# A change to a kernel

A Trainium2 kernel in raw Bass. Each change is traced through the code before it is run; then its result is given, and at the end why.

## The inputs

The reference program's inputs, by name, type and shape:

~~~text
x: float32 [16, 128, 256]
ctx_512: float32 [16, 128, 64]
L0_xattn_Wq: float32 [256, 256]
L0_xattn_Wkv_expand: float32 [512, 64]
L0_xattn_Wout: float32 [256, 256]
L0_ffn_gate_w: float32 [256, 32]
L0_ffn_w_gate: float32 [32, 256, 96]
L0_ffn_w_up: float32 [32, 256, 96]
L0_ffn_w_down: float32 [32, 96, 256]
~~~

## The kernel

This version passes the check below. Parts that the changes do not touch are left out, as marked.

~~~python
import itertools
from contextlib import ExitStack
import concourse.bass as bass
from concourse import mybir
F32 = mybir.dt.float32
BF16 = mybir.dt.bfloat16
I32 = mybir.dt.int32
ALU = mybir.AluOpType
ACT = mybir.ActivationFunctionType
ET = mybir.EngineType
AX_X = mybir.AxisListType.X
P = 128
NB, D = 16, 256
NH, HD = 16, 16
SEG, DIL = 64, 2
GR = SEG // DIL
NG = P // GR
PAIRS = D // 32
LAT = 64
NE, INTER, TOPK = 32, 96, 8
CAP = 2 * (NB * P * TOPK // NE)
XW = D + 2 * NE
QT = CAP // P
STRIDE = (QT + 1) * P
MAXB = NB * P * TOPK // P + NE
UN = 8
AHEAD = 3
TAB = MAXB + 2 * UN
LEAD = UN - 2
IDLE = 2 * UN + 2
XG_ROWS = NE * STRIDE + IDLE * P
Y_ROWS = NB * P * TOPK
YW = TOPK * D
YB = 10
LAST = (4, 4, 4, 2, 2)
GU = 2 * 2 * INTER
WX = GU + D
FAR = 65536.0
EPS = 1e-5
LOW = -87.3
FIRST_CONST = 4
B_CONST = FIRST_CONST + 23
N_CONST = 49
assert MAXB % UN == 0
class Steps:
    def __init__(self, sem, names):
        self.sem, self.names = sem, names.split()
    def at(self, tile, name):
        return len(self.names) * tile + self.names.index(name) + 1
def there(tile):
    return not isinstance(tile, int) or tile >= 0
ROOT = "veps"
def first_token(g):
    return SEG * (g // DIL) + g % DIL
def build(nc, x, ctx_in, wq, wkv, wout, gate_w, w_gate, w_up, w_down, out):
    stack = ExitStack()
    with stack:
        def sb(name, shape, dt=F32):
            return stack.enter_context(nc.sbuf_tensor(name, shape, dt))
        def sem(name):
            return stack.enter_context(nc.semaphore(name))
        xg = nc.dram_tensor("queues", (XG_ROWS, XW), F32).ap()
        yr = nc.dram_tensor("results", (Y_ROWS, D), F32).ap()
        bank = [stack.enter_context(nc.psum_tensor(f"bank{i}", [P, 512], F32)) for i in range(8)]
# ... lines 65 to 80 left out
        before = sb("before", [P, P], BF16)
# ... lines 82 to 160 left out
        xtT = sb("xtT", [P, 2, 2, P])
        th = sb("th", [P, 2, INTER])
        tg = sb("tg", [P, 2, INTER])
        hg = sb("hg", [P, 2, INTER])
        hT = sb("hT", [INTER, 2, P])
        wcol = sb("wcol", [P, UN, 2], I32)
        ys = sb("ys", [P, UN, D])
# ... lines 168 to 196 left out
        peH = Steps(sem("peH"), "count place table")
        dveH = Steps(sem("dveH"), "took nblk nblkb skipb cum past tp n n2 fe fx tg tw tx")
        peF = {n: sem(f"peF_{n}") for n in ("xT", "gu", "hT", "y")}
        actF = {n: sem(f"actF_{n}") for n in ("xT", "th", "y")}
        dveF = {n: sem(f"dveF_{n}") for n in ("w", "tg", "hg", "hT")}
        drained = sem("drained")
        paired = sem("paired")
# ... lines 204 to 222 left out
        def three_stages(eng, step, tables):
            def at(k, par):
                if isinstance(k, int):
                    step(*(t if 0 <= t < NB else None for t in (k, k - 1, k - 2)), par)
                else:
                    step(k, k - 1, k - 2, par)
# ... lines 229 to 237 left out
        def neighbours(engine, entries, most):
            return nc.values_load_multi_w_load_instructions(
                entries, engines=(engine,), min_val=0, max_val=most,
                skip_runtime_bounds_check_because="the tables hold rows and columns of these arrays only")[1]
        def pad_queues(eng, engine, first, last):
            for e0 in range(first, last, 8):
                rows = neighbours(engine, tab_p[0:1, e0:e0 + 8], NE * STRIDE - P)
                for r in rows:
                    eng.dma_start(xg[bass.ds(r, P), :], zeros[:, :]).then_inc(pad_zero, 16)
        def store(eng, b, first, last):
            for g in range(first, last):
                t0 = first_token(g)
                eng.dma_start(out[b, t0:t0 + DIL * (GR - 1) + 1:DIL, :],
                              fin[GR * g:GR * (g + 1), b % 4, :]).then_inc(stored[b % 4], 16)
        def combined(k):
            return wall[:, k * YW:(k + 1) * YW]
        @block.sync
        def _(sp):
            def load_x(g, b0, b1, s):
                t0 = first_token(g)
                sp.dma_start(xs[GR * g:GR * (g + 1), b0:b1, :],
                             x[b0:b1, t0:t0 + DIL * (GR - 1) + 1:DIL, :].rearrange("b i d -> i b d")
                             ).then_inc(s, 16)
# ... lines 261 to 286 left out
            def load_block(t, s, row):
                sp.dma_start(xt[:, s, :], xg[bass.ds(row, P), :]).then_inc(xt_in[s], 16)
            def rows_of(first):
                return neighbours(ET.SP, tab_x[0:1, bass.ds(first, UN)], XG_ROWS - P)
            for t, row in zip((0, 1), rows_of(0)[LEAD:]):
                load_block(t, t, row)
            for t, row in zip(range(2, UN + 2), rows_of(UN)):
                if t >= UN:
                    sp.wait_ge(peF["xT"], t - UN + 1)
                    sp.wait_ge(dveF["w"], t - UN + 1)
                load_block(t, t % UN, row)
            with sp.Fori(0, rounds) as j:
                rows = rows_of(j * UN + 2 * UN)
                for u in range(UN):
                    t = j * UN + u
                    turned = sp.snap(t + 3)
                    sp.wait_ge(peF["xT"], turned)
                    sp.wait_ge(dveF["w"], turned)
                    load_block(t, (u + 2) % UN, rows[u])
            sp.wait_ge(drained, 1)
            def load_results(b):
                r = b * P * TOPK
                sp.dma_start(combined(b % YB), yr[r:r + P * TOPK, :].rearrange("(p k) d -> p (k d)", k=TOPK)
                             ).then_inc(y_in[b % YB], 16)
# ... lines 311 to 321 left out
        def _(pool):
            n = 0
            def put(op, *args, **kw):
                nonlocal n
                if n:
                    pool.wait_ge(consts, n)
                op(*args, **kw).then_inc(consts, 1)
                n += 1
            def mask_x(a, par):
                if isinstance(a, int) and a in (0, 2):
                    pool.wait_ge(x_in[a // 2], 16 * NG)
                    pool.wait_ge(ctx_loaded[a // 2], 16)
                if there(a - 2):
                    pool.wait_ge(peA.sem, peA.at(a - 2, "o"))
                pool.tensor_tensor(gm[:, par, :], xs[:, bass.ds(a, 1), :].rearrange("p a d -> p (a d)"),
                                   own[:, :], ALU.mult).then_inc(poolA.sem, 1)
                pool.tensor_copy(ct[:, par, 0:LAT], cs[:, bass.ds(a, 1), :].rearrange("p a d -> p (a d)")
                                 ).then_inc(poolA.sem, 1)
# ... lines 340 to 367 left out
            def late_constants():
                put(pool.memset, zeros[:, 0:D + NE], 0.0)
                put(pool.memset, zeros[:, D + NE:XW].bitcast(I32), int(FAR))
                put(pool.memset, onesb[:, :], 1.0)
                put(pool.memset, ones32[:, :], 1.0)
# ... lines 373 to 393 left out
            def root_r(k):
                pool.wait_ge(dveN.sem, dveN.at(k, "vr"))
                pool.tensor_tensor(rz[:, 1:2], ve[:, 1:2], power[:, 1:2], ALU.pow
                                   ).then_inc(poolN.sem, 2 if isinstance(k, int) and k >= NB else 1)
            def root_a(k):
                pool.wait_ge(dveN.sem, dveN.at(k, "va"))
                pool.tensor_tensor(rz[:, 0:1], ve[:, 0:1], power[:, 0:1], ALU.pow
                                   ).then_inc(poolN.sem, 2 if isinstance(k, int) and k < 2 else 1)
            def step(a, b, r, par):
                if isinstance(a, int) and a == 0:
                    mask_x(1, 1)
                    root_a(0)
                    late_constants()
                    pool.wait_ge(consts, n)
                if a is not None and not (isinstance(a, int) and a >= NB - 2):
                    mask_x(a + 2, par)
                if isinstance(a, int) and a == 1:
                    for u in range(UN):
                        pool.indirect_dma_start(
# ... lines 413 to 419 left out
                if r is not None:
# ... lines 421 to 423 left out
                    for k in range(TOPK):
                        if k == 3 and not (isinstance(r, int) and r == NB - 1):
                            root_r(r + 3)
                        if k == 6 and not (isinstance(r, int) and r >= NB - 3):
                            root_a(r + 3)
                        pool.indirect_dma_start(
# ... lines 430 to 435 left out
            def touch():
                pool.tensor_tensor(pscrap[:, :], ident[0:1, 0:1], ident[0:1, 1:2], ALU.add).then_inc(held, 1)
# ... lines 438 to 441 left out
            with pool.Fori(0, rounds) as j:
                for u in range(UN):
                    pool.wait_ge(held, j * UN + (u + 1))
                    pool.wait_ge(actF["y"], j * UN + (u + 3))
                    touch()
                    pool.indirect_dma_start(
# ... lines 448 to 463 left out
        def _(pe):
# ... lines 465 to 480 left out
            def scores(b, g, par):
                m = g // 2
                pe.matmul(pS[g % 2][:, :], identb[:, :],
                          causal[:, :].unsqueeze(1).to_broadcast([P, 4, P]),
                          start=True, stop=False)
                pe.matmul(pS[g % 2][:, :], qS[:, g % 2, m, :], kP[:, par, m, :, :],
                          start=False, stop=True).then_inc((peS if g < 2 else peB).sem, 1)
            def turn_probs(b, g, bank_read):
                exp_done = actB if g else actE
                pe.wait_ge(exp_done.sem, exp_done.at(b, f"e{g}"))
                if bank_read is not None:
                    pe.wait_ge(*bank_read)
                for q in range(4):
                    ins = pe.transpose(pT[g % 2][:, q * P:(q + 1) * P], pr[:, g % 2, q, :], ident[:, :])
                ins.then_inc(peB.sem, 1)
            def values(b, g, par):
                pe.wait_ge(actB.sem, actB.at(b, f"T{g}"))
                m, s = g // 2, g % 2
                for q in range(4):
                    ins = pe.matmul(pO[32 * q:32 * q + 32, m * P:(m + 1) * P],
                                    vX[:, par, 4 * m + q, 2 * s:2 * s + 2, :].rearrange("p a c -> p (a c)"),
                                    prT[:, s, q, :], start=(s == 0), stop=(s == 1),
                                    tile_position=(0, 32 * q))
                ins.then_inc(peB.sem, 1)
            def front(a, par, r=None):
                if there(a - 1):
                    pe.wait_ge(dveA.sem, dveA.at(a - 1, "scale"))
                    pe.wait_ge(actA.sem, actA.at(a - 1, "v"))
# ... lines 509 to 519 left out
            def step(a, b, r, par):
# ... lines 521 to 526 left out
                if b is not None:
                    if there(b - 1):
                        pe.wait_ge(dveY.sem, dveY.at(b - 1, "add"))
                    values(b, 0, pb)
# ... lines 531 to 544 left out
                                           ident[:, :])
                    ins.then_inc(peR.sem, 1)
                if b is not None:
                    scores(b, 3, pb)
                    values(b, 1, pb)
                    turn_probs(b, 2, (actB.sem, actB.at(b, "T0")))
                if r is not None:
                    if a is not None:
                        pe.wait_ge(dveA.sem, dveA.at(a, "scale"))
                    pe.wait_ge(actX.sem, actX.at(r + 2, "r"))
                    for kk in range(2):
                        ins = pe.matmul(pA[:, 0:NE], xT[:, 1, kk, :], gw[:, kk, :],
                                        start=(kk == 0), stop=(kk == 1))
                    ins.then_inc(peR.sem, 1)
                if a is not None:
                    pe.wait_ge(actA.sem, actA.at(a, "cT"))
                    for m in range(2):
                        pe.matmul(pC[:, m * P:(m + 1) * P], wkvT[:, m * P:(m + 1) * P], cT[:, :],
                                  start=True, stop=True)
                    pe.matmul(pC[:, D:2 * D], cT[:, :], wkvT[:, D:2 * D], start=True, stop=True
                              ).then_inc(peA.sem, 1)
                if a is not None:
                    pe.wait_ge(dveN.sem, dveN.at(a, "x1"))
                    for kk in range(2):
                        ins = pe.transpose(pX[:, kk * P:(kk + 1) * P], x1[:, par, kk * P:(kk + 1) * P], ident[:, :])
                    ins.then_inc(peA.sem, 1)
                if b is not None:
                    values(b, 2, pb)
                if a is not None:
                    pe.wait_ge(actX.sem, actX.at(a, "a"))
                if a is not None:
                    for m in range(2):
                        for kk in range(2):
                            ins = pe.matmul(pX[:, m * P:(m + 1) * P], wqT[:, kk, m * P:(m + 1) * P],
                                            xT[:, 0, kk, :], start=(kk == 0), stop=(kk == 1))
                    ins.then_inc(peA.sem, 1)
                if r is not None:
                    pe.wait_ge(dveR.sem, dveR.at(r, "pickb"))
                    pe.matmul(pA[:, NE:2 * NE], before[:, :], pickb[:, :], start=True, stop=False)
                    pe.matmul(pA[:, NE:2 * NE], onesb[:, :], seen[:, :], start=False, stop=True
                              ).then_inc(peR.sem, 1)
                if b is not None:
                    turn_probs(b, 3, (actB.sem, actB.at(b, "T1")))
                if a is not None:
                    pe.wait_ge(dveK, a + 1)
                    pe.wait_ge(actA.sem, actA.at(a, "q"))
                    scores(a, 0, par)
                if a is not None and not (isinstance(a, int) and a == NB - 1):
                    front(a + 1, 1 - par, r)
                if b is not None:
                    values(b, 3, pb)
                if b is not None:
                    pe.wait_ge(dveB.sem, dveB.at(b, "rX"))
                    for m in range(2):
                        ins = pe.transpose(pO[:, D + m * P:D + (m + 1) * P],
                                           rX[:, 8 * m:8 * m + 8, :].rearrange("p h c -> p (h c)"), ident[:, :])
                    ins.then_inc(peB.sem, 1)
                if a is not None:
                    if b is not None:
                        pe.wait_ge(actB.sem, actB.at(b, "e3"))
                    scores(a, 1, par)
                if b is not None:
                    pe.wait_ge(dveB.sem, dveB.at(b, "oT"))
                    for kk in range(2):
                        ins = pe.matmul(pO[:, D:2 * D], oT[:, kk, :], woT[:, kk, :],
                                        start=(kk == 0), stop=(kk == 1))
                    ins.then_inc(peB.sem, 1)
            front(0, 0)
            pe.wait_ge(consts, B_CONST)
            def tables():
                pe.wait_ge(dveR.sem, dveR.at(NB - 1, "seen"))
                pe.wait_ge(actB.sem, actB.at(NB - 1, "T3"))
                pe.matmul(pW[0:NE, NE:NE + 1], seen[:, :], onesb[:, 0:1], start=True, stop=True
                          ).then_inc(peH.sem, 1)
                pe.wait_ge(dveH.sem, dveH.at(0, "skipb"))
                pe.matmul(pW[0:NE, NE + 1:NE + 2], upto[:, :], nblkb[:, :], start=True, stop=True)
                pe.matmul(pW[0:1, 96:96 + NE], took[:, :], ident[0:NE, 0:NE], start=True, stop=True)
                pe.matmul(pW[0:1, 130:131], nblkb[:, :], onesb[0:NE, 0:1], start=True, stop=True
                          ).then_inc(peH.sem, 1)
                pe.wait_ge(dveH.sem, dveH.at(0, "n"))
                pe.matmul(pW[0:1, 140:140 + TAB], onesb[0:NE, 0:1], past[:, :], start=True, stop=True)
                pe.matmul(pW[0:1, 326:326 + TAB], skipb[:, :], past[:, :], start=True, stop=True
                          ).then_inc(peH.sem, 1)
                pe.wait_ge(dveH.sem, dveH.at(0, "tx"))
            three_stages(pe, step, tables)
            pe.wait_ge(experts_loaded, 16 * 3 * (NE // 8))
            rounds = pe.value_load(tab_n[0:1, 0:1], min_val=1, max_val=MAXB // UN)
            def block_T(t, u, j):
                s = u % UN
                pe.wait_ge(xt_in[s], 16 * (j + (u // UN + 1)))
                if there(t - 2):
                    pe.wait_ge(actF["xT"], t - 1)
                for kk in range(2):
                    ins = pe.transpose(bank[u % 2][:, kk * P:(kk + 1) * P],
                                       xt[:, s, kk:D:2], ident[:, :])
                ins.then_inc(peF["xT"], 1)
            def gu(t, u, e):
                pe.wait_ge(actF["xT"], t + 1)
                if there(t - 2):
                    pe.wait_ge(dveF["hg"], t - 1)
                for kk in range(2):
                    ins = pe.matmul(bank[2 + u % 2][:, 0:2 * INTER].rearrange("p (g i) -> p g i", g=2),
                                    xtT[:, u % 2, kk, :],
                                    wall[:, bass.ds(e, GU)].rearrange(
                                        "p (g k i) -> p g k i", g=2, k=2)[:, :, kk, :],
                                    start=(kk == 0), stop=(kk == 1))
                ins.then_inc(peF["gu"], 1)
            def turn_h(t, u):
                pe.wait_ge(dveF["hg"], t + 1)
                pe.transpose(bank[4 + u % 2][0:INTER, 0:P], hg[:, u % 2, :], ident[:, :]
                             ).then_inc(peF["hT"], 1)
            def down(t, u, e):
                pe.wait_ge(dveF["hT"], t + 1)
                pe.wait_ge(actF["y"], t + 1)
                pe.matmul(bank[6 + u % 2][:, 0:D], hT[:, u % 2, :], wall[0:INTER, bass.ds(e, WX)][:, GU:WX],
                          start=True, stop=True).then_inc(peF["y"], 1)
            for t in range(3):
                block_T(t, t, 0)
            last_two = [nc.alloc_register(ET.PE, f"last_two{u}") for u in range(2)]
            carried = [bass.RuntimeValue.of_register_unchecked(r).with_bounds(min_val=0, max_val=(NE - 1) * WX) for r in last_two]
            for t, e in zip((0, 1), neighbours(ET.PE, tab_g[0:1, LEAD:UN], (NE - 1) * WX)):
                pe.reg_mov(last_two[t], e)
                gu(t, t, e)
            turn_h(0, 0)
            with pe.Fori(0, rounds) as j:
                e = neighbours(ET.PE, tab_g[0:1, bass.ds(j * UN + UN, UN)], (NE - 1) * WX)
                for u in range(UN):
                    t = j * UN + u
                    block_T(t + 3, u + 3, j)
                    gu(t + 2, u, e[u])
                    turn_h(t + 1, u + 1)
                    down(t, u, e[u - 2] if u >= 2 else carried[u])
                for u in range(2):
                    pe.reg_mov(last_two[u], e[UN - 2 + u])
            for b in range(NB):
                ps = bank[b % 8]
                if b >= 8:
                    pe.wait_ge(actC, b - 7)
                pe.wait_ge(y_in[b % YB], 16 * (b // YB + 1))
                for n in range(6, TOPK):
                    pe.matmul(ps[:, 0:D], ident[:, :], combined(b % YB)[:, n * D:(n + 1) * D],
                              start=(n == 6), stop=False)
                pe.wait_ge(pooled, b + 1)
                pe.matmul(ps[:, 0:D], ident[:, :], pair_z[:, b % 4, :], start=False, stop=False)
                pe.wait_ge(paired, b + 1)
                for n in range(2):
                    pe.matmul(ps[:, 0:D], ident[:, :], pair_y[:, b % 4, n * D:(n + 1) * D], start=False, stop=False)
                pe.wait_ge(kept, b + 1)
                pe.matmul(ps[:, 0:D], ident[:, :], xs[:, b, :], start=False, stop=True).then_inc(peC, 1)
        @block.scalar
        def _(act):
            act.dma_start(pr[:, 0, :, :].rearrange("p a b -> p (a b)").rearrange("p (m d) -> p m d", m=2),
                          wq.rearrange("(m p) d -> p m d", p=P)).then_inc(small_loaded, 16)
            act.dma_start(pr[:, 1, :, :].rearrange("p a b -> p (a b)").rearrange("p (m d) -> p m d", m=2),
                          wout.rearrange("(m p) d -> p m d", p=P)).then_inc(small_loaded, 16)
            act.dma_start(prT[:, 0, 0:2, :].rearrange("p a b -> p (a b)").rearrange("p (m l) -> p m l", m=4),
                          wkv.rearrange("(m p) l -> p m l", p=P)).then_inc(small_loaded, 16)
            act.dma_start(gw[:, :, :], gate_w.rearrange("(k p) e -> p k e", p=P)).then_inc(small_loaded, 16)
            act.wait_ge(consts, FIRST_CONST)
            act.wait_ge(wt_ps, 1)
            act.copy(wqT[:, :, :].rearrange("p a b -> p (a b)"), bank[4][:, :]).then_inc(wt_sb, 1)
            act.copy(woT[:, :, :].rearrange("p a b -> p (a b)"), bank[5][:, :]).then_inc(wt_sb, 1)
            act.copy(wkvT[0:LAT, :], bank[6][0:LAT, :]).then_inc(wt_sb, 1)
            def exps(b, g):
                max_done = dveB if g else dveM
                act.wait_ge(max_done.sem, max_done.at(b, f"m{g}"))
                for q in range(4):
                    hd = 8 * (g // 2) + 2 * q + g % 2
                    ins = act.activation(pr[:, g % 2, q, :], pS[g % 2][:, q * P:(q + 1) * P], ACT.Exp,
                                         bias=nmax[:, 4 * g + q:4 * g + q + 1], accum_out=den[:, hd:hd + 1])
                ins.then_inc((actB if g else actE).sem, 1)
            def probs_T(b, g):
                act.wait_ge(peB.sem, peB.at(b, f"T{g}"))
                act.copy(prT[:, g % 2, :, :].rearrange("p a b -> p (a b)"), pT[g % 2][:, :]).then_inc(actB.sem, 1)
            def flat2(t):
                return t.rearrange("p a b -> p (a b)")
            def exps_A(a):
                act.wait_ge(dveA.sem, dveA.at(a, "sub"))
                act.activation(flat2(eA[:, :, :]), flat2(sA[:, :, :]), ACT.Exp, scale=float(HD) ** -0.5
                               ).then_inc(actA.sem, 1)
            def turned_context(a):
                act.wait_ge(peA.sem, peA.at(a, "cT"))
                act.copy(cT[:, :], pC[:, 0:P]).then_inc(actA.sem, 1)
            def step(a, b, r, par):
                if b is not None:
                    exps(b, 1)
                    probs_T(b, 0)
                    probs_T(b, 1)
                    exps(b, 2)
                if r is not None:
                    act.wait_ge(peR.sem, peR.at(r, "x2T"))
                    act.copy(xT[:, 1, :, :].rearrange("p a b -> p (a b)"), pX[:, D:2 * D]
                             ).then_inc(actX.sem, 1 if a is not None else 2)
                if isinstance(a, int) and a == 0:
                    act.wait_ge(consts, B_CONST)
                if b is not None:
                    probs_T(b, 2)
                if a is not None:
                    act.wait_ge(peA.sem, peA.at(a, "x1T"))
                    act.copy(xT[:, 0, :, :].rearrange("p a b -> p (a b)"), pX[:, 0:D]
                             ).then_inc(actX.sem, 1 if r is not None else 2)
                if b is not None:
                    exps(b, 3)
                if r is not None:
                    act.wait_ge(dveR.sem, dveR.at(r, "clamp"))
                    act.activation(er[:, :], lc[:, :], ACT.Exp).then_inc(actR.sem, 1)
                if a is not None:
                    act.wait_ge(dveK, a + 1)
                    act.copy(vX[:, par, :, 0:4:3, :],
                             pC[:, D:2 * D].rearrange("p (j s c) -> p j s c", s=2, c=HD)).then_inc(actA.sem, 1)
                    act.wait_ge(peA.sem, peA.at(a, "q"))
                    for s in range(2):
                        ins = act.activation(flat2(qS[:, s, :, :]), pX[:, 0:D], ACT.Copy, scale=qmask[:, s:s + 1])
                    ins.then_inc(actA.sem, 1)
                if b is not None:
                    probs_T(b, 3)
                if a is not None and not (isinstance(a, int) and a == NB - 1):
                    turned_context(a + 1)
                if a is not None:
                    exps(a, 0)
                if b is not None:
                    act.wait_ge(peB.sem, peB.at(b, "rT"))
                    act.copy(flat2(rT[:, :, :]), pO[:, D:2 * D]).then_inc(actB.sem, 1)
                if a is not None and not (isinstance(a, int) and a == NB - 1):
                    exps_A(a + 1)
            turned_context(0)
            exps_A(0)
            three_stages(act, step, lambda: None)
            act.wait_ge(dveH.sem, dveH.at(0, "tp"))
            pad_queues(act, ET.Activation, NE // 2, NE)
            act.wait_ge(dveH.sem, dveH.at(0, "tx"))
            rounds = act.value_load(tab_n[0:1, 0:1], min_val=1, max_val=MAXB // UN)
            def block_T(t, u):
                act.wait_ge(peF["xT"], t + 1)
                if there(t - 2):
                    act.wait_ge(peF["gu"], t - 1)
                act.copy(xtT[:, u % 2, :, :].rearrange("p a b -> p (a b)"), bank[u % 2][:, 0:D]
                         ).then_inc(actF["xT"], 1)
            def tanh(t, u):
                act.wait_ge(peF["gu"], t + 1)
                if there(t - 2):
                    act.wait_ge(dveF["tg"], t - 1)
                act.activation(th[:, u % 2, :], bank[2 + u % 2][:, 0:INTER], ACT.Tanh, scale=0.5
                               ).then_inc(actF["th"], 1)
            def y(t, u):
                act.wait_ge(peF["y"], t + 1)
                act.wait_ge(dveF["w"], t + 1)
                act.activation(ys[:, u, :], bank[6 + u % 2][:, 0:D], ACT.Copy,
                               scale=wcol[:, u, 0:1].bitcast(F32)).then_inc(actF["y"], 1)
            for k in range(2):
                act.copy(spare[0:1, k:k + 1], tab_n[0:1, 0:1]).then_inc(actF["y"], 1)
            for t in range(3):
                block_T(t, t)
            for t in range(2):
                tanh(t, t)
            with act.Fori(0, rounds) as j:
                for u in range(UN):
                    t = j * UN + u
                    block_T(t + 3, u + 3)
                    tanh(t + 2, u)
                    y(t, u)
            b = 0
            for c, n in enumerate(LAST):
                for i in range(n):
                    if b >= 4:
                        act.wait_ge(stored[b % 4], 16 * NG * (b // 4))
                    act.wait_ge(dveC[c].sem, dveC[c].at(0, "r"))
                    act.activation(fin[:, b % 4, :], bank[b % 8][:, 0:D], ACT.Identity,
                                   bias=nb[:, c % 2, i:i + 1], scale=rs[:, c % 2, i:i + 1]).then_inc(actC, 1)
                    b += 1
                    act.wait_ge(actC, b)
                    store(act, b - 1, 0, 2)
        @block.vector
        def _(dve):
            def hold(k=0):
                return dve.memset(scrap[0:1, k:k + 1], 0.0)
            def stats(steps, t, names, i, src):
                dve.bn_stats(st6[:, i, :], src).then_inc(steps.sem, 1)
                dve.wait_ge(steps.sem, steps.at(t, names[0]))
                hold()
                dve.bn_aggr(mv[:, i, :], st6[:, i, :]).then_inc(steps.sem, 1)
            def variance(i0, i1):
                n = slice(i0, i1)
                var = mv[:, n, 1:2].rearrange("p n o -> p (n o)")
                return dve.tensor_scalar(ve[:, n], var, EPS, None, ALU.add)
            def scaled(dst, src, i):
                return dve.tensor_scalar(dst, src, mv[:, i, 0:1], rz[:, i:i + 1], ALU.subtract, ALU.mult)
            def xrow(t):
                return xs[:, bass.ds(t, 1), 0:D].rearrange("p t d -> p (t d)")
            def flat2(t):
                return t[:, :, :].rearrange("p a b -> p (a b)")
            def maxes(b, g):
                scores_done, steps = (peB if g > 1 else peS), (dveB if g else dveM)
                dve.wait_ge(scores_done.sem, scores_done.at(b, f"S{g}"))
                dve.tensor_reduce(nmax[:, 4 * g:4 * g + 4],
                                  pS[g % 2][:, :].rearrange("p (h k) -> p h k", h=4),
                                  AX_X, ALU.max, negate=True).then_inc(steps.sem, 1)
            def shifted_scores(a):
                dve.wait_ge(peA.sem, peA.at(a, "s"))
                scr = pA[:, D:2 * D].rearrange("p (j k) -> p j k", j=PAIRS)
                dve.tensor_reduce(mA[:, :], scr, AX_X, ALU.max).then_inc(dveA.sem, 1)
                dve.wait_ge(dveA.sem, dveA.at(a, "max"))
                dve.tensor_tensor(sA[:, :, :], scr, mA[:, :].unsqueeze(2).to_broadcast([P, PAIRS, GR]),
                                  ALU.subtract).then_inc(dveA.sem, 1)
            def turn_x(a, par):
                dve.wait_ge(poolA.sem, poolA.at(a, "gm"))
                dve.transpose(gT[:, :], gm[:, par, :]).then_inc(dveA.sem, 1)
            def keys(a, par):
                dve.wait_ge(peA.sem, peA.at(a, "kv"))
                for q in range(4):
                    rows = slice(32 * q, 32 * q + 32)
                    ins = dve.tensor_copy(kP[rows, par, :, q, :], pC[rows, 0:D].rearrange("p (m k) -> p m k", m=2))
                ins.then_inc(dveK, 1)
            def step(a, b, r, par):
                if a is not None:
                    A, s = (lambda name: dveA.at(a, name)), dveA.sem
                if b is not None:
                    B, v = (lambda name: dveB.at(b, name)), dveB.sem
                if r is not None:
                    R, t = (lambda name: dveR.at(r, name)), dveR.sem
                if b is not None:
                    maxes(b, 1)
                if a is not None:
                    dve.wait_ge(actA.sem, actA.at(a, "e"))
                    dve.tensor_reduce(dA[:, :], eA[:, :, :], AX_X, ALU.add).then_inc(s, 1)
                    dve.wait_ge(s, A("sum"))
                    dve.reciprocal(rA[:, :], dA[:, :]).then_inc(s, 1)
                    dve.transpose(flat2(eAT), flat2(eA)).then_inc(s, 1)
                if r is not None:
                    dve.wait_ge(peB.sem, peB.at(r, "y"))
                    dve.tensor_tensor(yB[:, :], pO[:, D:2 * D], x1[:, par, :], ALU.add).then_inc(dveY.sem, 1)
                    dve.wait_ge(dveY.sem, dveY.at(r, "add"))
                    stats(dveY, r, ("stats",), 1, yB[:, :])
                    dve.wait_ge(dveY.sem, dveY.at(r, "aggr"))
                    variance(1, 2).then_inc(dveN.sem, 1)
                if b is not None:
                    maxes(b, 2)
                if r is not None:
                    dve.wait_ge(poolN.sem, poolN.at(r + 2, "r"))
                    if there(r - 2):
                        dve.wait_ge(scattered[par], 16 * TOPK // 2 * (r - par))
                        dve.wait_ge(kept, r - 1)
# ... lines 887 to 901 left out
                if a is not None:
                    dve.wait_ge(poolN.sem, poolN.at(a, "a"))
                    scaled(x1[:, par, :], oA[:, :], 0).then_inc(dveN.sem, 1)
                if a is not None and not (isinstance(a, int) and a == NB - 1):
                    turn_x(a + 1, 1 - par)
                if a is not None and r is None:
                    if a == 0:
                        dve.wait_ge(consts, B_CONST)
                    keys(a, par)
                if r is not None:
                    if isinstance(r, int) and r == 0:
                        dve.wait_ge(consts, N_CONST)
                    dve.wait_ge(peR.sem, peR.at(r, "lg"))
                    lg = pA[:, 0:NE]
                    dve.tensor_reduce(top[:, :], lg, AX_X, ALU.max).then_inc(t, 1)
                    dve.wait_ge(t, R("top"))
                    dve.tensor_scalar(lc[:, :], lg, top[:, 0:1], LOW, ALU.subtract, ALU.max).then_inc(t, 1)
                    dve.wait_ge(t, R("clamp"))
                    hold()
                    dve.max(m8[:, :], lc[:, :]).then_inc(t, 1)
                    dve.wait_ge(t, R("m8"))
                    hold()
                    dve.match_replace(lr[:, :], m8[:, :], lc[:, :], 1.0).then_inc(t, 1)
                    dve.wait_ge(t, R("mr"))
                    dve.tensor_scalar(pickb[:, :], lr[:, :], 0.5, None, ALU.is_gt).then_inc(t, 1)
                    if a is not None:
                        keys(a, par)
                    dve.wait_ge(t, R("pickb"))
                    dve.tensor_tensor_scan(x2[:, par, D + NE:XW].bitcast(I32), ones32[:, :], pickb[:, :],
                                           row0[:, bass.ds(r, 1)], ALU.mult, ALU.add).then_inc(t, 1)
                    dve.wait_ge(actR.sem, actR.at(r, "e"))
                    dve.scalar_tensor_tensor(ew[:, :], er[:, :], 1.0, pickb[:, :], ALU.mult, ALU.mult,
                                             accum_out=es[:, :]).then_inc(t, 1)
                    dve.wait_ge(t, R("ew"))
                    dve.reciprocal(ri[:, :], es[:, :]).then_inc(t, 1)
                if r is not None:
                    dve.wait_ge(peR.sem, peR.at(r, "pos"))
                    pos = pA[:, NE:2 * NE]
                    dve.scalar_tensor_tensor(away[:, :], pos, -1.0, ufar[:, :], ALU.mult, ALU.add).then_inc(t, 1)
                    dve.scalar_tensor_tensor(fits[:, :], pos, float(CAP), pickb[:, :], ALU.is_lt, ALU.mult
                                             ).then_inc(t, 1)
                    dve.wait_ge(t, R("fits"))
                    dve.scalar_tensor_tensor(x2[:, par, D:D + NE],
                                             ew[:, :], ri[:, 0:1], fits[:, :], ALU.mult, ALU.mult).then_inc(t, 1)
                    dve.tensor_tensor(seen[:, :], seen[:, :], pickb[:, :], ALU.add).then_inc(t, 1)
                    dve.tensor_tensor(away[:, :], away[:, :], fits[:, :], ALU.mult).then_inc(t, 1)
                    dve.wait_ge(t, R("near8"))
                    hold()
                    dve.max(near[:, :], away[:, :]).then_inc(t, 1)
                if b is not None:
                    dve.wait_ge(actB.sem, actB.at(b, "e3"))
                    dve.reciprocal(rden[:, :], den[:, :]).then_inc(v, 1)
                    dve.wait_ge(v, B("inv"))
                    dve.tensor_copy(rX[:, :, :], rden[:, :].unsqueeze(2).to_broadcast([P, NH, HD])).then_inc(v, 1)
                if a is not None:
                    maxes(a, 0)
                if r is not None:
                    dve.wait_ge(t, R("near"))
                    dve.tensor_scalar(xidx[:, par, :], near[:, :], -1.0, FAR, ALU.mult, ALU.add).then_inc(t, 1)
                if a is not None and not (isinstance(a, int) and a == NB - 1):
                    shifted_scores(a + 1)
                if b is not None:
                    dve.wait_ge(actB.sem, actB.at(b, "rT"))
                    dve.tensor_tensor(flat2(oT), pO[:, 0:D], flat2(rT), ALU.mult).then_inc(v, 1)
            turn_x(0, 0)
            shifted_scores(0)
            def tables():
                H, s = (lambda name: dveH.at(0, name)), dveH.sem
                dve.wait_ge(peH.sem, peH.at(0, "count"))
                dve.tensor_scalar(took[:, :], pW[0:NE, NE:NE + 1], float(CAP), None, ALU.min).then_inc(s, 1)
                dve.wait_ge(s, H("took"))
                dve.tensor_scalar(junk[:, :], thr[:, :], took[:, 0:1], 0.0, ALU.is_lt, ALU.add,
                                  accum_out=nblk[:, :]).then_inc(s, 1)
                dve.wait_ge(s, H("nblk"))
                dve.tensor_copy(nblkb[:, :], nblk[:, :]).then_inc(s, 1)
                dve.tensor_scalar(skipb[:, :], nblk[:, :], -1.0, float(STRIDE // P), ALU.mult, ALU.add).then_inc(s, 1)
                dve.wait_ge(peH.sem, peH.at(0, "place"))
                dve.tensor_copy(cum[:, :], pW[0:NE, NE + 1:NE + 2]).then_inc(s, 1)
                dve.wait_ge(s, H("cum"))
                dve.tensor_scalar(past[:, :], blk[:, :], cum[:, 0:1], None, ALU.is_ge).then_inc(s, 1)
                dve.tensor_tensor(tab_p[0:1, :], pW[0:1, 96:96 + NE], eoff[0:1, :], ALU.add).then_inc(s, 1)
                dve.tensor_scalar(tjunk[:, :], blk[0:1, 0:MAXB:UN], pW[0:1, 130:131], 0.0, ALU.is_lt, ALU.add,
                                  accum_out=rnds[:, :]).then_inc(s, 1)
                dve.wait_ge(s, H("n"))
                dve.tensor_scalar(tab_n[0:1, :], rnds[:, :], 1.0, None, ALU.max).then_inc(s, 1)
                dve.wait_ge(peH.sem, peH.at(0, "table"))
                dve.tensor_scalar(tab_f[0:1, 0, :], pW[0:1, 140:140 + TAB], float(NE - 1), None, ALU.min
                                  ).then_inc(s, 1)
                dve.tensor_tensor(tab_f[0:1, 1, :], pW[0:1, 326:326 + TAB], blk[0:1, :], ALU.add).then_inc(s, 1)
                dve.wait_ge(s, H("fe"))
                for tab, first, times, plus in ((tab_g, LEAD, WX, 0), (tab_w, LEAD, 1, D)):
                    dve.tensor_scalar(tab[0:1, first:first + TAB], tab_f[0:1, 0, :], float(times), float(plus),
                                      ALU.mult, ALU.add).then_inc(s, 1)
                dve.wait_ge(s, H("fx"))
                dve.tensor_scalar(tab_x[0:1, LEAD:LEAD + TAB], tab_f[0:1, 1, :], float(P), None, ALU.mult
                                  ).then_inc(s, 1)
            three_stages(dve, step, tables)
            dve.wait_ge(dveH.sem, dveH.at(0, "tx"))
            rounds = dve.value_load(tab_n[0:1, 0:1], min_val=1, max_val=MAXB // UN)
            def weights(t, u, j, column):
                dve.wait_ge(xt_in[u % UN], 16 * (j + (u // UN + 1)))
                dve.wait_ge(y_out[u % UN], 16 * (j + (u // UN + 1)))
                pair = xt[:, u % UN, bass.ds(column, NE + 1)][:, 0:NE + 1:NE].bitcast(I32)
                dve.tensor_scalar(wcol[:, u % UN, :], pair, 0, None, ALU.bitwise_or).then_inc(dveF["w"], 1)
            def gate(t, u):
                if there(t - 2):
                    dve.wait_ge(peF["hT"], t - 1)
                dve.wait_ge(actF["th"], t + 1)
                ps = bank[2 + u % 2]
                dve.scalar_tensor_tensor(tg[:, u % 2, :], th[:, u % 2, :], 1.0, ps[:, 0:INTER], ALU.add, ALU.mult
                                         ).then_inc(dveF["tg"], 1)
                dve.wait_ge(dveF["tg"], t + 1)
                dve.scalar_tensor_tensor(hg[:, u % 2, :], tg[:, u % 2, :], 0.5, ps[:, INTER:2 * INTER],
                                         ALU.mult, ALU.mult).then_inc(dveF["hg"], 1)
            def h_T(t, u):
                dve.wait_ge(peF["hT"], t + 1)
                dve.tensor_copy(hT[:, u % 2, :], bank[4 + u % 2][0:INTER, 0:P]).then_inc(dveF["hT"], 1)
            for t, column in zip((0, 1), neighbours(ET.DVE, tab_w[0:1, 0:UN], D + NE - 1)[LEAD:]):
                weights(t, t, 0, column)
            for t in range(2):
                gate(t, t)
            h_T(0, 0)
            with dve.Fori(0, rounds) as j:
                columns = neighbours(ET.DVE, tab_w[0:1, bass.ds(j * UN + UN, UN)], D + NE - 1)
                for u in range(UN):
                    t = j * UN + u
                    weights(t + 2, u + 2, j, columns[u])
                    gate(t + 2, u)
                    h_T(t + 1, u + 1)
            for u in range(UN):
                dve.wait_ge(xt_in[u], rounds * 16 + (32 if u < 2 else 16))
                hold(2 + u)
            for u in range(UN):
                dve.wait_ge(y_out[u], rounds * 16 + 16)
                ins = hold(2 + UN + u)
            ins.then_inc(drained, 1)
            def pairs_of(b):
                dve.wait_ge(y_in[b % YB], 16 * (b // YB + 1))
                if b >= 4:
                    dve.wait_ge(peC, b - 3)
                yb = combined(b % YB)
                dve.tensor_tensor(pair_y[:, b % 4, :], yb[:, 0:2 * D], yb[:, 2 * D:4 * D], ALU.add).then_inc(paired, 1)
            ends = list(itertools.accumulate(LAST))
            for b in range(2):
                pairs_of(b)
            added = 2
            for c, n in enumerate(LAST):
                C, s = (lambda name: dveC[c].at(0, name)), dveC[c].sem
                first = ends[c] - n
                for i in range(n):
                    if added < NB:
                        pairs_of(added)
                        added += 1
                    dve.wait_ge(peC, first + i + 1)
                    stats(dveC[c], 0, (f"s{i}",), i, bank[(first + i) % 8][:, 0:D])
                dve.wait_ge(s, C(f"a{n - 1}"))
                variance(0, n).then_inc(s, 1)
                dve.wait_ge(poolG, c + 1)
                if c >= 2:
                    dve.wait_ge(actC, ends[c - 2])
                dve.scalar_tensor_tensor(nb[:, c % 2, 0:n], mv[:, 0:n, 0:1].rearrange("p n o -> p (n o)"), -1.0,
                                         rz[:, 0:n], ALU.mult, ALU.mult).then_inc(s, 1)
                dve.tensor_copy(rs[:, c % 2, 0:n], rz[:, 0:n]).then_inc(s, 1)
_INS = ["x", "ctx_512", "L0_xattn_Wq", "L0_xattn_Wkv_expand", "L0_xattn_Wout", "L0_ffn_gate_w",
        "L0_ffn_w_gate", "L0_ffn_w_up", "L0_ffn_w_down"]
def kernel(**inputs):
    import numpy as np
    import concourse.bacc as bacc
    from concourse.bass_utils import run_bass_kernel_spmd
    nc = bacc.Bacc("TRN2", target_bir_lowering=False, num_devices=1)
    arrays, args = {}, []
    for name in _INS:
        a = np.ascontiguousarray(inputs[name])
        arrays[f"in_{name}"] = a
        args.append(nc.dram_tensor(f"in_{name}", a.shape, mybir.dt.from_np(a.dtype), kind="ExternalInput").ap())
    out = nc.dram_tensor("out_0", (NB, P, D), F32, kind="ExternalOutput").ap()
    build(nc, *args, out)
    r = run_bass_kernel_spmd(nc, [arrays], core_ids=[0])
    return r.results[0]["out_0"]
~~~

## The check

Each version is built for the chip and then run in the instruction-level simulator with its race detector on. The run must end, and the outputs must be finite and agree with the reference within bounds. A version can fail by a data race, a semaphore race, a deadlock, NaN or inf, wrong values, a read of memory that it has not written, or a refusal by the build. The simulator fills memory that was never written with NaN and refuses most reads of bytes that still belong to an earlier tile.

## Change 1, to the kernel above

~~~diff
--- before.py
+++ after.py
@@ -632,7 +632,7 @@
             def block_T(t, u, j):
                 s = u % UN
                 pe.wait_ge(xt_in[s], 16 * (j + (u // UN + 1)))
-                if there(t - 2):
+                if isinstance(t, int) and t >= 2:
                     pe.wait_ge(actF["xT"], t - 1)
                 for kk in range(2):
                     ins = pe.transpose(bank[u % 2][:, kk * P:(kk + 1) * P],
@@ -640,8 +640,6 @@
                 ins.then_inc(peF["xT"], 1)
             def gu(t, u, e):
                 pe.wait_ge(actF["xT"], t + 1)
-                if there(t - 2):
-                    pe.wait_ge(dveF["hg"], t - 1)
                 for kk in range(2):
                     ins = pe.matmul(bank[2 + u % 2][:, 0:2 * INTER].rearrange("p (g i) -> p g i", g=2),
                                     xtT[:, u % 2, kk, :],
@@ -655,7 +653,6 @@
                              ).then_inc(peF["hT"], 1)
             def down(t, u, e):
                 pe.wait_ge(dveF["hT"], t + 1)
-                pe.wait_ge(actF["y"], t + 1)
                 pe.matmul(bank[6 + u % 2][:, 0:D], hT[:, u % 2, :], wall[0:INTER, bass.ds(e, WX)][:, GU:WX],
                           start=True, stop=True).then_inc(peF["y"], 1)
             for t in range(3):
@@ -776,19 +773,16 @@
             rounds = act.value_load(tab_n[0:1, 0:1], min_val=1, max_val=MAXB // UN)
             def block_T(t, u):
                 act.wait_ge(peF["xT"], t + 1)
-                if there(t - 2):
+                if isinstance(t, int) and t >= 2:
                     act.wait_ge(peF["gu"], t - 1)
                 act.copy(xtT[:, u % 2, :, :].rearrange("p a b -> p (a b)"), bank[u % 2][:, 0:D]
                          ).then_inc(actF["xT"], 1)
             def tanh(t, u):
                 act.wait_ge(peF["gu"], t + 1)
-                if there(t - 2):
-                    act.wait_ge(dveF["tg"], t - 1)
                 act.activation(th[:, u % 2, :], bank[2 + u % 2][:, 0:INTER], ACT.Tanh, scale=0.5
                                ).then_inc(actF["th"], 1)
             def y(t, u):
                 act.wait_ge(peF["y"], t + 1)
-                act.wait_ge(dveF["w"], t + 1)
                 act.activation(ys[:, u, :], bank[6 + u % 2][:, 0:D], ACT.Copy,
                                scale=wcol[:, u, 0:1].bitcast(F32)).then_inc(actF["y"], 1)
             for k in range(2):
@@ -1004,8 +998,6 @@
                 pair = xt[:, u % UN, bass.ds(column, NE + 1)][:, 0:NE + 1:NE].bitcast(I32)
                 dve.tensor_scalar(wcol[:, u % UN, :], pair, 0, None, ALU.bitwise_or).then_inc(dveF["w"], 1)
             def gate(t, u):
-                if there(t - 2):
-                    dve.wait_ge(peF["hT"], t - 1)
                 dve.wait_ge(actF["th"], t + 1)
                 ps = bank[2 + u % 2]
                 dve.scalar_tensor_tensor(tg[:, u % 2, :], th[:, u % 2, :], 1.0, ps[:, 0:INTER], ALU.add, ALU.mult
~~~

### Trace

1. The diff, hunk by hunk.
 - PE `block_T`: the wait on `actF["xT"]` stays only for a Python int t >= 2. It guards bank[0..1].
 - PE `gu`: the wait on `dveF["hg"]` goes. It guards bank[2..3].
 - PE `down`: the wait on `actF["y"]` goes. It guards bank[6..7].
 - ACT `block_T`: the wait on `peF["gu"]` stays only for int t >= 2. It guards xtT.
 - ACT `tanh`: the wait on `dveF["tg"]` goes. It guards th.
 - ACT `y`: the wait on `dveF["w"]` goes. It guards wcol and ys.
 - DVE `gate`: the wait on `peF["hT"]` goes. It guards hg and tg.
 Increments, operands, shapes and sizes are unchanged.

2. Loop orders, with t = j*8+u.
 - PE: block_T(t+3), gu(t+2), turn_h(t+1), down(t).
 - ACT: block_T(t+3), tanh(t+2), y(t).
 - DVE: weights(t+2), gate(t+2), h_T(t+1).
 The prologues issue block_T(0..2), then gu(0), gu(1), turn_h(0) on PE; block_T(0..2), tanh(0), tanh(1) on ACT; weights(0..1), gate(0..1), h_T(0) on DVE. In the loop t is a runtime value, so both `isinstance` tests are false there; in the prologue block_T(2) keeps its wait.

3. Can PE block_T(t+3) overwrite its bank before ACT has copied block t+1? That needs xT >= t+2. The preceding trip ran gu(t+1), whose kept line `pe.wait_ge(actF["xT"], t + 1)` gives exactly t+2. At t=0, block_T(3) needs 2 and prologue gu(1) waited for 2. At t=8, block_T(11) needs 10 and gu(9), at u=7 of trip 0, waited for 10. The kept prologue wait covers block_T(2). Closed.

4. Can gu(t+2) overwrite bank[2+u%2] while block t is read? It needs hg >= t+1. turn_h(t), one trip earlier, has `pe.wait_ge(dveF["hg"], t + 1)`. At t=0, turn_h(0) in the prologue waited for 1. hg(t) itself waits for tg(t), and that for th(t), so the tanh read is finished too. Closed.

5. Can down(t) overwrite bank[6+u%2] while y(t-2) reads it? No direct wait remains. In the same trip gu(t+2) comes earlier and waits for xT >= t+3, the increment of ACT block_T(t+2). ACT issues that in trip t-1, after y(t-2) in trip t-2. For t=2: y(0) in trip 0, block_T(4) in trip 1, gu(4) waits for 5, then down(2). For t=9: y(7) at u=7 of trip 0, then block_T(11) at u=0, and gu(11) waits for 12.
 This rests on ACT finishing in order. The Trainium skill's PSUM page calls ScalarE's queue strict FIFO and says engine-attached updates fire on completion, so the copy's increment stands behind y(t-2). For t=0 and 1 the spare copies precede block_T(0) on ACT, and gu(0) waited for block_T(0); earlier ACT use of the banks is still behind that.

6. ACT block_T(t+3) overwrites xtT of block t+1 and needs gu >= t+2. tanh(t+1), one trip earlier, waited for `peF["gu"], t + 1`, which is t+2. At t=0, tanh(1) waited for 2; block_T(2) keeps its line. Closed.

7. tanh(t+2) overwrites th[u%2], read by tg(t), so it needs tg >= t+1. It waits for gu >= t+3. PE issued gu(t+2) after turn_h(t) waited for hg >= t+1, and hg(t) follows `dve.wait_ge(dveF["tg"], t + 1)`. At t=0 turn_h(0) supplies it. Closed by the longer chain.

8. y(t) reads wcol and writes ys. It waits for peF y >= t+1, which comes from down(t), which waited for hT >= t+1, which is h_T(t) on DVE. weights(t) precedes h_T(t) there: weights(0) is in the prologue before h_T(0); weights(10) is issued at t=8 and h_T(10) at t=9. Is the wcol write landed? The gate operations stand between, and the Trainium skill's VectorE page reports that even one intervening DVE operation removes the stale read on the engine itself; FIFO completion covers the crossing to ACT. The `y_out` wait inside weights(t) comes before h_T(t) too, so ys is free of the old scatter.

9. gate(t+2) overwrites hg[u%2], read by turn_h(t), and needs peF hT >= t+1. h_T(t), one trip earlier, waited for exactly that; at t=0 prologue h_T(0) waited for 1. turn_h(t) waited for hg(t), so the old tg has been read as well. Closed.

10. No wait was added and no increment moved, so no new cycle appears. In the last trip the chains use the same preceding trip, and `drained` with its y_out waits is untouched. The partly omitted scatter is not changed.

11. Every removed wait is implied by a kept one. The riskiest accesses are down(t) into bank 6/7, closed by gu's `actF["xT"]` wait, and y(t) reading wcol, closed by the hT-to-y chain. Both need in-order completion on ACT and DVE as the detector models it, which leaves a small risk of a reported race. The forecast is a pass.

Verdict before the run: it passes the check (chance of passing: 86 in 100).

### Result

The version passed the check. It also gave the right result on a Trainium2 chip.

## Why change 1 passed

A near version failed with a data race:

~~~text
RaceCondition: Single-core race (core 0)
WRITE(xtT) without proper synchronization with prior op READ(xtT) which is PE instruction #2009, but this WRITE is only synchronized with PE instructions through #2008.
Prior Instruction I-2391 :  PE Matmult out=[dt.float32@bank2_set:[[512, 128], [1, 192]]] in=[dt.float32@wall_set:R[PE_tmp_2389][[20480, 128], [192, 2], [1, 96]], dt.float32@xtT_set:[[512, 128], [1, 128]]] start_tensor_calc=True stop_tensor_calc=False tile_size=(128, 128) tile_position=(0, 0) 
Current Instruction I-3454 : ACT TensorCopy wait:S[peF_xT]>=3 out=[dt.float32@xtT_set:[[512, 128], [1, 256]]] in=[dt.float32@bank0_set:[[512, 128], [1, 256]]]  update:S[actF_xT]++1
~~~

From that version to this one:

~~~diff
--- before.py
+++ after.py
@@ -774,4 +774,6 @@
             def block_T(t, u):
                 act.wait_ge(peF["xT"], t + 1)
+                if isinstance(t, int) and t >= 2:
+                    act.wait_ge(peF["gu"], t - 1)
                 act.copy(xtT[:, u % 2, :, :].rearrange("p a b -> p (a b)"), bank[u % 2][:, 0:D]
                          ).then_inc(actF["xT"], 1)
~~~

The place where the near version breaks is ACT `block_T(2)` in the prologue. It overwrites the `xtT` slot of block 0, since `u % 2` is 0, while PE `gu(0)` may still be reading it. ACT issues `block_T(0..2)` before any `tanh`, so nothing earlier there has waited on `peF["gu"]`. PE also issues its three `block_T` before `gu(0)`, so `peF["xT"]` >= 3 says nothing about that matmul. The kept `if isinstance(t, int) and t >= 2:` with `act.wait_ge(peF["gu"], t - 1)` asks for `gu` >= 1.

The near version lacks those two lines. Its message names this pair: ACT I-3454, waiting only for `peF_xT` >= 3, writes `xtT` against the read by PE Matmult I-2391, synchronized through #2008 when #2009 is needed.

In the loop no such wait is needed: `block_T(t+3)` needs `gu` >= t+2, and `tanh(t+1)`, one block earlier on ACT (in the prologue for t = 0), waited for exactly that. The other removed waits are implied likewise: `down(t)` through `gu(t+2)`'s wait for `xT` >= t+3, `y(t)` through the `hT`-to-`y` chain.

The deciding rule, that a slot read by a compute instruction of another engine is rewritten only after the completion increment of that instruction, or of a later compute instruction or drain on that engine, has been waited for, directly or through a chain, comes from code and message. In-order ACT and DVE queues come from the PSUM page.

The trace in hindsight. The forecast was right. Step 6 decided it: it gives the loop cover through `tanh(t+1)` and says "block_T(2) keeps its line", the line whose absence made the near version race. It did not spell out why the prologue needs it, and step 11 ranked `down(t)` and `y(t)` as riskier. Step 11's doubt, whether the detector credits in-order completion on ACT and DVE, is settled by the pass for these chains; the correct chip run is separate evidence. Step 8's claim about `ys` depends on what increments `y_out`, and those lines are left out.

To carry over. When waits in a software-pipelined loop are dropped because an earlier wait on the same engine implies them, recheck the prologue separately: its issue order may lack that earlier wait, as ACT's three `block_T` before the first `tanh` do here.
